# A change to a kernel

A Trainium2 kernel in raw Bass. Each change is traced through the code before it is run; then its result is given, and at the end why.

## The inputs

The reference program's inputs, by name, type and shape:

~~~text
L0_attn_x: float32 [2, 1024, 256]
L0_attn_norm_w: float32 [256]
L0_attn_norm_b: float32 [256]
L0_attn_x_proj_w: float32 [256, 256]
L0_attn_dt_proj_w: float32 [256, 128]
L0_attn_dt_proj_b: float32 [256]
L0_attn_A_log: float32 [256, 64]
L0_attn_D_param: float32 [256]
L0_attn_out_proj_w: float32 [256, 256]
L0_ffn_gate_w: float32 [64, 256]
L0_ffn_gate_bias: float32 [64]
L0_ffn_w_up_shared: float32 [256, 512]
L0_ffn_w_down_shared: float32 [512, 256]
L0_ffn_w1_experts: float32 [64, 256, 128]
L0_ffn_w2_experts: float32 [64, 128, 256]
~~~

## The kernel

This version passes the check below. Parts that the changes do not touch are left out, as marked.

~~~python
import numpy as np
import concourse.bass as bass
from concourse import mybir
from contextlib import ExitStack
P = 128
T = 2048
NBATCH = 2
L = T // NBATCH
D = 256
N = 64
RANK = 128
PERIOD = 64
EXPERTS, TOPK, GROUPS, TOPG = 64, 6, 8, 4
INTER, SHARED = 128, 512
SCALE = 2.5
EPS = 1e-5
BIG = 1e30
TT = T // P
BLK = 8
CH = D // BLK
PAIRS = CH // 2
SL = NBATCH * PAIRS
GRP = 8
PRE = 1
NPRE = PRE * SL
LATE = (BLK - 1) * SL + 7
COMB = 2
ON_PE = 4
EARLY = 16
MBUF = 3
NPAIR = 80
SLOTS = SL // 2 * (BLK - 1 - PRE)
REST = 14
FIRST = 2
DEFER = 0
NMT = 2 * NPAIR
NXT = NMT
DLEAD, GLEAD, ULEAD = 2, 4, 3
SUB = 4
NPK = 4
NGS = 4
GSLEAD = 8
YPART = {1: (0, 6), 3: (6, 11), 5: (11, 16)}
assert LATE == (BLK - 1) * SL + GSLEAD - 1 and NMT >= (T * TOPK + EXPERTS * (P - 1)) // P
PARTS = 3
ROWS = PARTS * 2 * SUB
RING = 18
def state_space_and_experts(nc, x, xprojT, dtT, vecs, A_l, outT, gateT, gbias, w_up, w_down, w_exp, out):
    f32, bf16 = mybir.dt.float32, mybir.dt.bfloat16
    i32, u32 = mybir.dt.int32, mybir.dt.uint32
    ALU, ACT, AX = mybir.AluOpType, mybir.ActivationFunctionType, mybir.AxisListType
    ctx = ExitStack()
    with ctx:
        def sb(name, shape, dt=f32):
            return ctx.enter_context(nc.sbuf_tensor(name, shape, dt))
        def sem(name):
            return ctx.enter_context(nc.semaphore(name))
        pk_d = nc.dram_tensor("pk_d", (NBATCH * D // (2 * SUB), P, 512), bf16, kind="Internal").ap()
        xg_d = nc.dram_tensor("xg_d", (NXT * P, D), f32, kind="Internal").ap()
        xs_d = nc.dram_tensor("xs_d", (T, D), f32, kind="Internal").ap()
        yg_d = nc.dram_tensor("yg_d", (NMT * P, D), f32, kind="Internal").ap()
        g_d = nc.dram_tensor("g_d", (D, NBATCH, L), f32, kind="Internal").ap()
        ys_d = nc.dram_tensor("ys_d", (D, NBATCH, L), f32, kind="Internal").ap()
        map_d = nc.dram_tensor("map_d", (2 * P, 1), u32, kind="Internal").ap()
        X = sb("X", [P, TT, D])
        XN = sb("XN", [P, TT, D])
        xnT = sb("xnT", [P, 2, T])
        vec = sb("vec", [P, 2, 4])
        wn = sb("wn", [P, TT, TOPK])
        slot = sb("slot", [P, TOPK, TT], i32)
        emap = sb("emap", [1, 2 * P], u32)
        ident = sb("ident", [P, P])
# ... lines 73 to 75 left out
        CB = sb("CB", [P, NBATCH, PERIOD, 32])
        H = sb("H", [P, 2 * GRP, L])
        U = sb("U", [P, 4, L])
        GS = sb("GS", [P, 2, L])
        PK = sb("PK", [P, NPK, 512], bf16)
        sel = sb("sel", [P, SUB, P], bf16)
        YS = sb("YS", [P, 2, P])
        XG = sb("XG", [P, MBUF, 2, D])
        WE = sb("WE", [P, MBUF, 2, 2 * INTER + D])
        W1 = WE[:, :, :, 0:2 * INTER].rearrange("p a u (k i) -> p a u k i", k=2)
        W2 = WE[:, :, :, 2 * INTER:]
        XT = sb("XT", [P, 2, 2, P])
        RL = sb("RL", [P, 2, P])
        AS = sb("AS", [P, 2, P])
        YO = sb("YO", [P, MBUF, 2, D])
        ps = ctx.enter_context(nc.psum_tensor("ps", [P, 8, 512], f32))
# ... lines 92 to 102 left out
        l_t = [H[:, 8, :], H[:, 10, :]]
        prt3 = [flat(GS[:, :, :]), flat(H[:, 11:13, :])]
        prt = [flat(H[:, 9:10, :]), YO[:, 0:2, :, :].rearrange("p m u d -> p (m u d)").bitcast(bf16)
               .rearrange("p (a t) -> p a t", t=L)]
        gslot = [X[:, 4 * n:4 * n + 4, :].rearrange("p a d -> p (a d)") for n in range(NGS)]
        wup = WE[:, 0, :, :]
        wdn = WE[:, 1, :, :].rearrange("p u (k m) -> p (u k) m", k=2)
        hid = [WE[:, 2, 0, :], WE[:, 2, 1, :], XG[:, 0, :, :].rearrange("p u d -> p (u d)"),
               XG[:, 1, :, :].rearrange("p u d -> p (u d)")]
        scaled = [XT[:, u, k, :] for u in range(2) for k in range(2)] + [RL[:, 0, :], RL[:, 1, :], AS[:, 0, :], AS[:, 1, :]]
        wo = sb("wo", [P, 2, D])
        dwo = sb("dwo", [P, 2, D])
        yT = X[:, :, :].rearrange("p a d -> p (a d)").rearrange("p (h b t) -> p h b t", h=2, b=NBATCH)
        sc = U[:, 2, :]
        scb = U[:, 0, :]
        ra = U[:, 1, :]
        rb = H[:, 7, :]
        OH = [H[:, 8 + k // 2, k % 2 * 512:(k % 2 + 1) * 512].bitcast(bf16) for k in range(TOPK)]
        pos = H[:, 11, :]
# ... lines 122 to 144 left out
        x_again = sem("x_again")
# ... lines 146 to 213 left out
        comb = sem("comb")
        scaled_ident = sem("scaled_ident")
        rows_summed = sem("rows_summed")
# ... lines 217 to 227 left out
        s_mo = [sem(f"moe_stored{b}") for b in range(MBUF)]
        s_y = [sem(f"y_{k}_loaded") for k in ("first_half", "second_half", "last_block", "last_groups")]
        s_g = [sem(f"rows_gathered{b}") for b in range(RING)]
        s_os = [sem(f"out_stored{b}") for b in range(2)]
        def row(n):
            n %= RING
            return WE[:, n // 4, n % 4 // 2, n % 2 * D:(n % 2 + 1) * D] if n < 12 else XG[:, (n - 12) // 2, n % 2, :]
        def at_least_0(value):
            return max(value, 0) if isinstance(value, int) else value
        def vector_tile(i):
            return i < NPRE or i >= LATE or i % 4 == 3
        def on_gpsimd(it, c):
            return not vector_tile(it * SL + c) if isinstance(it, int) else c % 4 != 3
        def by_gpsimd(it, c):
            if isinstance(it, int):
                return sum(not vector_tile(i) for i in range(it * SL + c))
            return (it - PRE) * (SL // 4 * 3) + c // 4 * 3 + min(c % 4, 3)
        def by_vector(it, c):
            if isinstance(it, int):
                return sum(vector_tile(i) for i in range(it * SL + c))
            return NPRE + (it - PRE) * (SL // 4) + c // 4
        def by_dma(it, c):
            if isinstance(it, int):
                return sum(not vector_tile(i) and i % 2 == 0 for i in range(it * SL + c))
            return (it - PRE) * (SL // 2) + (c + 1) // 2
        def by_act(it, c):
            if isinstance(it, int):
                return sum(not vector_tile(i) and i % 4 == 1 for i in range(it * SL + c))
            return (it - PRE) * (SL // 4) + (c + 2) // 4
        def dma_slot(c):
            return c // 2 % NGS
        def act_slot(c):
            return c // 4 % 2
        def g_rows_dma(it, c):
            return on_gpsimd(it, c) and c % 2 == 0
        def g_copy_act(it, c):
            return on_gpsimd(it, c) and c % 4 == 1
        def two_g(it, c):
            return isinstance(it, int) and (it * SL + c < NPRE or it * SL + c >= LATE)
        def half_g(it, c):
            return not two_g(it, c) and not on_gpsimd(it, c)
        def a_tile(c):
            return ps[:, 2 * (c % 2):2 * (c % 2) + 2, :].rearrange("p a c -> p (a c)")
        def copy_step(i, k):
            return {(NPRE + 1, 0): 28, (NPRE + 1, 1): 29, (NPRE + 5, 0): 30}.get((i, k), i - 8 + 2 * k)
        def copies(it, s):
            n = it * SL + s if isinstance(it, int) else 3 * SL + s
            return [(k, i - n + s) for i in range(n, n + 10) for k in range(2)
                    if NPRE <= i < LATE and i % 4 == 1 and copy_step(i, k) == n]
        def beyond(it, c):
            return isinstance(it, int) and it * SL + c >= BLK * SL
        PAIR_SLOT = [n for n in range(FIRST, SLOTS - 2) if (n - FIRST) % REST != REST - 1][:NPAIR]
        assert len(PAIR_SLOT) == NPAIR
        def pair_in(n):
            return PAIR_SLOT.index(n) if n in PAIR_SLOT else None
        def pairs_until(n):
            return sum(a <= n for a in PAIR_SLOT)
        def rows_in(s):
            return [((s - COMB) // 2, ON_PE // 2 * (s % 2) + k) for k in range(ON_PE // 2)] if COMB <= s < COMB + 2 * TT else []
        def sums(t):
            return ps[:, 6, 0:D]
        def added(t, k):
            return 3 * t + k - ON_PE + 1
        block = ctx.enter_context(nc.Block())
        JOBS = ([(kind, 2 * g + h, who) for g in range(4) for kind, who in (("xn2T", "dve"), ("xnT", "act")) for h in range(2)]
                + [("dpre", q, "act") for q in range(3)] + [("dt", q, "dve") for q in range(2)]
                + [("dpre", 3, "act")] + [("dt", q, "dve") for q in range(2, 4)]
                + [("logit", q, "act") for q in range(2)] + [("B", q, "act") for q in range(4)]
                + [("C", q, "dve") for q in range(2)]
                + [("prefix", q, "act") for q in range(4)] + [("dt", q, "dve") for q in range(4, 8)])
        JN = {(k, q): n for n, (k, q, _) in enumerate(JOBS)}
        def bank_user(n):
            return n - 8 if n < 36 else n - 4
        def job_bank(n):
            return n % 8 if n < 36 else n - 36
        assert JN["prefix", 0] == 32 and JN["dt", 4] == 36 and [job_bank(JN["B", q]) for q in (2, 3)] == [4, 5]
        SH_FIRST, SH_LAST = 12, 24
        def shared_bank(step):
            return 4 + step % 2 if step < SH_LAST else 6
        def evac_no(n):
            return sum(1 for _, _, c in JOBS[:n + 1] if c == JOBS[n][2])
        @block.sync
        def _(sp):
# ... lines 311 to 325 left out
            def store_zeros(first, last):
                for c in range(first, last):
                    sp.dma_start(zr[:, 8 * c:8 * c + 8, :], zeros).then_inc(zeros_stored, 16)
# ... lines 329 to 334 left out
            def load_rates(block_no, b):
                sp.dma_start(Acur[:, b, :], Aneg[:, bass.ds(block_no * PAIRS, PAIRS)]).then_inc(s_acur[b], 16)
            def load_sub(block_no, q):
                sub = q // (PAIRS // SUB) * (D // (2 * SUB)) + q % (PAIRS // SUB)
                sp.dma_start(PK[:, q % NPK, :],
                             pk_d[bass.ds(block_no * (PAIRS // SUB) + sub, 1)].rearrange("s (c r) t -> (s r) c t", r=16))\
                    .then_inc(s_pk[q % NPK], 16)
            def load_g(block_no, c):
                b, pair = c // PAIRS % NBATCH, c % PAIRS
                for d2 in (1, 0):
                    sp.dma_start(gslot[dma_slot(c)][d2 * N:(d2 + 1) * N, :],
                                 g_d[bass.ds(block_no * CH + 2 * pair + d2, 1), b, :].broadcast_to((N, L)))\
                        .then_inc(s_gs[dma_slot(c)], 16)
# ... lines 348 to 384 left out
            def load_inputs(p):
                sp.dma_start(XG[:, p % MBUF, :, :],
                             xg_d[p * 2 * P:(p + 1) * 2 * P, :].rearrange("(u p) d -> p u d", p=P))\
                    .then_inc(s_mx[p % MBUF], 16)
            def experts_of(p):
                return [sp.value_load(emap[0:1, bass.ds(p * 2 + u, 1)], min_val=0, max_val=EXPERTS - 1)
                        for u in range(2)]
            def load_weights(es, p):
                for u in range(2):
                    sp.dma_start(WE[:, p % MBUF, u, :],
                                 w_exp[bass.ds(es[u], 1)].rearrange("e p n -> (e p) n")).then_inc(s_we[p % MBUF], 16)
            def store_group(F, blk, s):
                par = s // GRP % 2
                sp.wait_ge(y_evac, F + 1)
                b, half = (s // PAIRS), (s // GRP) % 2
                for d2 in range(2):
                    dst = ys_d.rearrange("(k w g q) b (r c) -> k w b q r g c", k=BLK, w=2, q=2, r=PERIOD)
                    dst = dst[bass.ds(blk, 1), half, b, d2].rearrange("k r g c -> (k r) g c")
                    src = YS[d2:P - 1 + d2:2, par, :].rearrange("r (g c) -> r g c", g=GRP)
                    sp.dma_start(dst, src).then_inc(s_ys[par], 16)
            def body(it, moe):
                for s in range(SL):
                    if it == 0 and s == 20:
                        sp.wait_ge(sh_copied, TT)
                        sp.dma_start(xs_d.rearrange("(k p) d -> p k d", p=P), X[:, :, :]).then_inc(xs_stored, 16)
                    if it == BLK - 2 and s == 0:
                        sp.dma_start(XN[:, :, :], xs_d.rearrange("(k p) d -> p k d", p=P)).then_inc(x_again, 16)
                    if it == PRE and s == 2 * FIRST - 4:
                        sp.wait_ge(scattered, 16 * TT * TOPK)
                        for p in range(MBUF):
                            load_inputs(p)
                            load_weights(experts_of(p), p)
                    if s % PAIRS == 0:
                        if not beyond(it, s + PAIRS):
                            sp.wait_ge(scan_done, it * SL + s)
                            load_rates(it + s // PAIRS, 1 - s // PAIRS)
                    if s % SUB == 0:
                        q = s // SUB + NPK - 1
                        if not beyond(it, q * SUB):
                            sp.wait_ge(dt_bcast, it * SL + (q - NPK + 1) * SUB + 1)
                            load_sub(it + q // (SL // SUB), q % (SL // SUB))
                    c = s + GSLEAD
                    if not beyond(it, c) and g_rows_dma(it, c):
                        n = by_gpsimd(it, c - 2 * NGS)
                        sp.wait_ge(xs_stored, 16)
                        if not isinstance(n, int) or it * SL + c - 2 * NGS >= NPRE:
                            sp.wait_ge(u_pool, n + 3)
                        load_g(it + c // SL, c % SL)
                    if s % GRP == GRP - 1:
                        F = it * 4 + s // GRP - 1
                        if not (isinstance(F, int) and F < 0):
                            ps_, pblk = ((s - GRP), it) if s >= GRP else (s - GRP + SL, it - 1)
                            store_group(F, pblk, ps_)
                    if it == BLK - 1 and s == 2 * GRP - 1:
                        sp.wait_ge(u_pool, by_gpsimd(BLK, 0) + 2)
                        for par in range(2):
                            sp.wait_ge(s_ys[par], 32 * ((BLK - 1) * 2))
                        sp.dma_start(yT[:, 0, :, :], ys_d[0:P, :, :]).then_inc(s_y[0], 16)
                        sp.dma_start(yT[0:P - CH, 1, :, :], ys_d[P:D - CH, :, :]).then_inc(s_y[1], 16)
                    if it == BLK - 1 and s == 26:
                        for par in range(2):
                            sp.wait_ge(s_ys[par], 32 * (BLK * 2 - 1))
                        sp.dma_start(yT[P - CH:, 1, 0, :], ys_d[D - CH:D, 0, :]).then_inc(s_y[2], 16)
                    if moe and s % 2 == 1:
                        n = (it - PRE) * (SL // 2) + s // 2
                        done, taken = pair_in(n - 2), pair_in(n)
                        if done is not None and done + MBUF < NPAIR:
                            es = experts_of(done + MBUF)
                            sp.wait_ge(moe_L2, done + 2)
                            load_weights(es, done + MBUF)
                        if taken is not None and taken + MBUF < NPAIR:
                            sp.wait_ge(moe_T, taken + 1)
                            load_inputs(taken + MBUF)
                        if done is not None:
                            sp.wait_ge(moe_out, done + 3)
                            sp.dma_start(yg_d[done * 2 * P:(done + 1) * 2 * P, :].rearrange("(u p) d -> p u d", p=P),
                                         YO[:, done % MBUF, :, :]).then_inc(s_mo[done % MBUF], 16)
            for it in range(PRE):
                body(it, False)
# ... lines 464 to 471 left out
            for k in range(TT):
                sp.wait_ge(out_ready, k + 1)
                sp.dma_start(out[k * P:(k + 1) * P, :], XN[:, k, :]).then_inc(s_os[k % 2], 16)
            for par in range(2):
                sp.wait_ge(s_os[par], 16 * TT // 2)
            for par in range(MBUF):
                sp.wait_ge(s_mo[par], 16 + 16 * len(range(par, NPAIR, MBUF)))
                sp.wait_ge(s_mx[par], 16 * len(range(par, NPAIR, MBUF)))
                sp.wait_ge(s_we[par], 32 * len(range(par, NPAIR, MBUF)))
        @block.gpsimd
        def _(pool):
            nc.gpsimd.memset(CB[:, :, :, :], 0.0).then_inc(zero_set, 1)
            nc.gpsimd.memset(ident[:, :], 0.0).then_inc(pchain, 1)
            nc.gpsimd.memset(sel[:, :, :], 0.0).then_inc(pchain, 1)
            pool.wait_ge(pchain, 1)
            nc.gpsimd.affine_select(out=ident[:, :], in_=ident[:, :], compare_op=ALU.not_equal, fill=1.0,
                                    base=0, pattern=[[-1, P]], channel_multiplier=1).then_inc(consts, 1)
# ... lines 489 to 494 left out
            for par in range(MBUF):
                nc.gpsimd.memset(YS[:, 0, 3 + par:4 + par], 0.0).then_inc(s_mo[par], 16)
            nc.gpsimd.iota(iota_e, pattern=[[1, EXPERTS]], base=0, channel_multiplier=0,
                           allow_small_or_imprecise_dtypes=True).then_inc(consts, 1)
            nc.gpsimd.iota(pid, pattern=[[P, 2]], base=0, channel_multiplier=1,
                           allow_small_or_imprecise_dtypes=True).then_inc(consts, 1)
            pool.wait_ge(pchain, 4)
            tv = tri.rearrange("p (g h) -> p g h", g=GROUPS)
            nc.gpsimd.affine_select(out=tv, in_=tv, compare_op=ALU.is_gt, fill=0.0, base=0,
                                    pattern=[[1, GROUPS], [-1, GROUPS]], channel_multiplier=0)\
                .then_inc(consts, 1)
            nc.gpsimd.affine_select(out=ltri, in_=ltri, compare_op=ALU.is_gt, fill=0.0, base=0,
                                    pattern=[[1, P]], channel_multiplier=-1).then_inc(consts, 1)
            pool.wait_ge(consts, 6)
            for a in range(PARTS):
                for g in range(4):
                    pool.wait_ge(sel_ready, 4 * a + g)
                    v = sel[32 * g:32 * g + 32, :, :].rearrange("p j (h n) -> p j h n", h=2)
                    nc.gpsimd.affine_select(out=v, in_=v, compare_op=ALU.not_equal, fill=1.0, base=-2 * SUB * a,
                                            pattern=[[-2, SUB], [-1, 2], [0, N]], channel_multiplier=1)\
                        .then_inc(sel_ready, 1)
            pool.wait_ge(sel_ready, 4 * PARTS)
            def scatter(n):
                k, t = n // TT, n % TT
                pool.indirect_dma_start(xg_d, bass.IndirectOffsetOnAxis(ap=slot[:, k, t:t + 1].bitcast(u32), axis=0),
                                        XN[:, t, :], None).then_inc(scattered, 16)
            def body(it):
                for s in range(SL):
                    c = s + GLEAD
                    if not beyond(it, c) and on_gpsimd(it, c):
                        rows = gslot[dma_slot(c)] if g_rows_dma(it, c) else GS[:, act_slot(c), :]
                        if g_rows_dma(it, c):
                            pool.wait_ge(s_gs[dma_slot(c)], (by_dma(it, c) - dma_slot(c)) * 32 // NGS + 32)
                        else:
                            pool.wait_ge(g_copied, 2 * by_act(it, c) + 2)
                        pool.wait_ge(scan_done, it * SL + c - 3)
                        b = c // PAIRS % NBATCH
                        nc.gpsimd.tensor_tensor(U[:, c % 4, :], rows, B2[:, b * L:(b + 1) * L],
                                                ALU.mult).then_inc(u_pool, 1)
                    i = it * SL + c - NPRE
                    if 0 <= i < 4 * (DEFER // 3) and i % 4 != 2:
                        scatter(TT * TOPK - DEFER + i // 4 * 3 + min(i % 4, 2))
                    n = it * SL + c - (LATE - EARLY)
                    if n == 0:
                        for par in range(MBUF):
                            pool.wait_ge(s_mo[par], 16 + 16 * len(range(par, NPAIR, MBUF)))
                    if 0 <= n < EARLY:
                        gather(n)
            def gather(n):
                t, k = n // TOPK, n % TOPK
                if t >= 3 and k < ON_PE:
                    pool.wait_ge(rows_summed, t - 2)
                elif t >= 3:
                    pool.wait_ge(comb, added(t - 3, k))
                pool.indirect_dma_start(row(n), None, yg_d,
                                        bass.IndirectOffsetOnAxis(ap=slot[:, k, t:t + 1].bitcast(u32), axis=0))\
                    .then_inc(s_g[n % RING], 16)
            def weight(k):
                pool.wait_ge(oh_ready, TOPK)
                if k >= 2:
                    pool.wait_ge(wn_summed, k - 1)
                nc.gpsimd.tensor_tensor(weighted[k % 2], OH[k], sc, ALU.mult).then_inc(oh_sc, 1)
            for k in range(TOPK):
                weight(k)
            pool.wait_ge(slots_ready, 1)
            pool.wait_ge(zeros_stored, 16 * (NXT // 8 + 4))
            for n in range(TT * TOPK - DEFER):
                scatter(n)
# ... lines 563 to 570 left out
        def _(act):
            act.wait_ge(stats_ready, 1)
            nc.scalar.activation(rstd[:, :, :], rtmp[:, :, :], ACT.Sqrt).then_inc(sqrt_ready, 1)
            for t in range(TT):
                act.wait_ge(xn_ready, t + 1)
                nc.scalar.activation(XN2[:, t, :], XN[:, t, :], ACT.Copy, scale=rstd[:, 1, t:t + 1]).then_inc(xn2_ready, 1)
            for q in range(8):
                act.wait_ge(job_done, JN["xnT", q] + 1)
# ... lines 579 to 581 left out
            for q in range(4):
                n = JN["dpre", q]
                act.wait_ge(job_done, n + 1)
                nc.scalar.copy(dpre[:, 512 * q:512 * q + 512], ps[:, job_bank(n), :]).then_inc(act_evac, 1)
            def log_of_one_plus(q):
                act.wait_ge(exp_ready, q + 1)
                if q >= 2:
                    act.wait_ge(g_stored, 16 * 2)
                nc.scalar.activation(l_t[q % 2], e_t[q], ACT.Ln, bias=1.0).then_inc(ln_ready, 1)
            def exp_of(q):
                act.wait_ge(z_ready, q + 1)
                nc.scalar.activation(e_t[q], e_t[q], ACT.Exp).then_inc(exp_ready, 1)
            def first_part(q, kind):
                act.wait_ge(g_done if kind else dt_done, q + 1)
                if q >= 2:
                    act.wait_ge(parts_stored, 16 * 12)
                nc.scalar.copy(prt3[q % 2][:, 2 * kind, :], upper(l_t[q % 2] if kind else z_t[q]))\
                    .then_inc(first_g if kind else first_t, 1)
            def second_part(q, kind):
                act.wait_ge(rest_g if kind else rest_t, q + 1)
                nc.scalar.copy(prt3[q % 2][:, 2 * kind + 1, :], upper(u_t[q % 2] if kind else e_t[q]))\
                    .then_inc(second_g if kind else second_t, 1)
# ... lines 604 to 622 left out
            for q in range(4):
                n = JN["B", q]
                act.wait_ge(job_done, n + 1)
                nc.scalar.copy(B2[:, 512 * q:512 * q + 512], ps[:, job_bank(n), :]).then_inc(act_evac, 1)
            act.wait_ge(wend_in, 16)
            for h in range(2):
                nc.scalar.activation(dwo[:, h, :], wo[:, h, :], ACT.Copy, scale=vec[:, h, 3:4]).then_inc(dwo_ready, 1)
            def shared_steps(first, last):
                for s in range(first, last):
# ... lines 632 to 639 left out
                    else:
                        t = 4 * q + i - 4
                        act.wait_ge(sh_mm, t + 1)
                        nc.scalar.copy(X[:, t, :], bank[:, 0:D]).then_inc(sh_copied, 1)
            shared_steps(0, SH_FIRST)
            for q in range(4):
                n = JN["prefix", q]
                act.wait_ge(job_done, n + 1)
                dst = pos if q < 2 else tot
                nc.scalar.copy(dst[:, 512 * (q % 2):512 * (q % 2) + 512], ps[:, job_bank(n), :]).then_inc(act_evac, 1)
            shared_steps(SH_FIRST, 20)
            exp_of(2)
# ... lines 652 to 666 left out
            def decay(it, c):
                b, pair = c // PAIRS % NBATCH, c % PAIRS
                if pair == 0:
                    act.wait_ge(s_acur[b], (it + c // SL + 1) * 16)
                act.wait_ge(dt_bcast, it * SL + c + 1)
                nc.scalar.activation(a_tile(c), a_tile(c), ACT.Exp, scale=Acur[:, b, pair:pair + 1]).then_inc(a_ready, 1)
            def turn(h, b, first, last):
                yv = yT[:, h, b, :].rearrange("p (r c) -> p c r", r=PERIOD)[:, first:last, :]
                zv = xnT[:, h, b * L:(b + 1) * L].rearrange("p (c r) -> p c r", r=PERIOD)[:, first:last, :]
                nc.scalar.copy(zv, yv).then_inc(y_turned, 1)
            def scale_ident(m):
                t, k = m // ON_PE, m % ON_PE
                if m == 0:
                    act.wait_ge(consts, 1)
                    act.wait_ge(slots_ready, 1)
                if t >= 2:
                    act.wait_ge(rows_summed, t - 1)
                nc.scalar.activation(scaled[m % len(scaled)], ident[:, :], ACT.Copy, scale=wn[:, t, k:k + 1])\
                    .then_inc(scaled_ident, 1)
            def evac_group(F, par):
                if isinstance(F, int) and F < 0:
                    return
                act.wait_ge(y_filled, F + 1)
                act.wait_ge(s_ys[par], at_least_0((F - par) * 16))
                nc.scalar.copy(YS[:, par, :], ps[:, 7, 0:P]).then_inc(y_evac, 1)
            def body(it, moe):
                for s in range(SL):
                    if not beyond(it, s + DLEAD):
                        decay(it, s + DLEAD)
                    if it == 0 and s % 2 == 1 and SH_LAST + s // 2 < 2 * TT:
                        shared_steps(SH_LAST + s // 2, SH_LAST + s // 2 + 1)
                    i = s // 2
                    n = (it - PRE) * (SL // 2) + i
                    done, middle, taken = ((pair_in(n - k) if moe and s % 2 == 0 else None) for k in (2, 1, 0))
                    if done is not None:
                        outputs(done)
                    if middle is not None:
                        m = middle + 1
                        act.wait_ge(moe_L1, m)
                        nc.scalar.activation(RL[:, :, :], ps[:, 4, 0:2 * P].rearrange("p (u t) -> p u t", u=2), ACT.Relu)\
                            .then_inc(moe_relu, 1)
                        act.wait_ge(moe_relu, m)
                        act.wait_ge(moe_L2, m)
                        nc.scalar.activation(AS[:, :, :], RL[:, :, :], ACT.Square).then_inc(moe_sq, 1)
                    if taken is not None:
                        act.wait_ge(moe_T, taken + 1)
                        nc.scalar.copy(XT[:, :, :, :].rearrange("p u k t -> p (u k t)"), ps[:, 6, :]).then_inc(moe_xT, 1)
                    for k, c in copies(it, s):
                        act.wait_ge(ga_bcast, 2 * by_act(it, c) + k + 1)
                        if k == 0 and not (isinstance(it, int) and it * SL + c - 8 < NPRE):
                            act.wait_ge(u_pool, by_gpsimd(it, c - 8) + 3)
                        nc.scalar.copy(GS[:, act_slot(c), 512 * k:512 * k + 512], ps[:, 5, :]).then_inc(g_copied, 1)
                    if it == BLK - 1 and s in (20, 21):
                        if s == 20:
                            act.wait_ge(s_y[0], 16)
                        turn(0, s - 20, 0, PERIOD // 4)
                    if it == BLK - 1 and s == SL - 1:
                        act.wait_ge(s_y[1], 16)
                        act.wait_ge(s_y[2], 16)
                        turn(1, 0, 0, PERIOD // 4)
                    if it == BLK - 1:
                        for t, k in rows_in(s + 1):
                            scale_ident(t * ON_PE + k)
                    if s % GRP == 5:
                        evac_group(it * 4 + s // GRP - 1, (s // GRP - 1) % 2)
            def outputs(p):
                act.wait_ge(moe_L2, p + 2)
                act.wait_ge(s_mo[p % MBUF], p // MBUF * 16 + 16)
                nc.scalar.copy(YO[:, p % MBUF, :, :].rearrange("p u d -> p (u d)"), ps[:, 6, :]).then_inc(moe_out, 1)
            for c in range(DLEAD):
                decay(0, c)
            for it in range(PRE):
                body(it, False)
            for it in range(PRE, BLK - 1):
                body(it, True)
            body(BLK - 1, False)
            for t, k in rows_in(SL + 1):
                scale_ident(t * ON_PE + k)
            evac_group(BLK * 4 - 1, 1)
            act.wait_ge(s_y[3], 32)
            for c in (0, 8):
                turn(1, 1, c, c + 8)
        @block.vector
        def _(dve):
            count = [0]
            def link(ins):
                count[0] += 1
                ins.then_inc(chain, 1)
                dve.wait_ge(chain, count[0])
            V = nc.vector
# ... lines 757 to 767 left out
            link(V.tensor_tensor(nwt[:, 0, :], nwt[:, 0, :], mv[:, :, 1], ALU.mult))
            V.tensor_scalar(rtmp[:, 1, :], nwt[:, 0, :], EPS, None, ALU.add).then_inc(stats_ready, 1)
            dve.wait_ge(sqrt_ready, 1)
            link(V.reciprocal(rstd[:, :, :], rstd[:, :, :]))
# ... lines 772 to 775 left out
            for k in range(TT):
                V.tensor_scalar(XN[:, k, :], X[:, k, :], mv[:, k, 0:1], rstd[:, 0, k:k + 1],
                                ALU.subtract, ALU.mult).then_inc(xn_ready, 1)
            dve.wait_ge(w_in, 80)
            for q in range(8):
# ... lines 781 to 783 left out
                V.tensor_scalar(xn2T[:, h, 512 * g4:512 * g4 + 512], ps[:, job_bank(n), :], vec[:, h, 0:1], vec[:, h, 1:2],
                                ALU.mult, ALU.add).then_inc(dve_evac, 1)
            def steps_of_two(h):
                two = (2 * h, 2 * h + 1)
                for q in two:
# ... lines 789 to 796 left out
                    dve.wait_ge(dve_evac, evac_no(n))
                    V.scalar_tensor_tensor(e_t[q], z_t[q], -1.0, z_t[q], ALU.mult, ALU.min).then_inc(z_ready, 1)
                for q in two:
                    b = q % 2
# ... lines 801 to 811 left out
                for q in two:
                    b = q % 2
                    V.tensor_tensor(l_t[b], z_t[q], xn2T[:, h, b * L:(b + 1) * L], ALU.mult).then_inc(g_done, 1)
                for q in two:
                    V.tensor_tensor(e_t[q], z_t[q], upper(z_t[q]), ALU.subtract).then_inc(rest_t, 1)
# ... lines 817 to 842 left out
            dve.wait_ge(a_exp, 1)
            V.tensor_scalar(Aneg[:, 0:P], Aneg[:, 0:P], -1.0, None, ALU.mult).then_inc(aneg_ready, 1)
            V.memset(Aneg[:, P:], 0.0).then_inc(aneg_ready, 1)
            bc8 = lambda a: a.unsqueeze(2).broadcast_to((P, P, 8))
# ... lines 847 to 883 left out
            for k in range(TOPK):
                dve.wait_ge(oh_sc, k + 1)
                V.tensor_reduce(wn[:, :, k], t64(weighted[k % 2]), AX.X, ALU.add).then_inc(wn_summed, 1)
            dve.wait_ge(wn_summed, TOPK)
            wsum = small[:, 640:656]
            link(V.tensor_reduce(wsum, wn[:, :, :], AX.X, ALU.add))
# ... lines 890 to 918 left out
            def summed(k, src):
                return V.tensor_reduce(rc[:, 256 + 16 * k:272 + 16 * k], t64(src), AX.X, ALU.add)
# ... lines 921 to 936 left out
            def product(it, c, k):
                b = c // PAIRS % NBATCH
                if two_g(it, c):
                    dve.wait_ge(g_bcast, 2 * by_vector(it, c) + 2)
                    V.tensor_tensor(U[:, c % 4, :].rearrange("p (a c) -> p a c", a=2), ps[:, 4:6, :],
                                    B2[:, b * L:(b + 1) * L].rearrange("p (a c) -> p a c", a=2), ALU.mult)\
                        .then_inc(g_used, 2)
                else:
                    dve.wait_ge(g_bcast, 2 * by_vector(it, c) + k + 1)
                    V.tensor_tensor(U[:, c % 4, 512 * k:512 * k + 512], ps[:, 4, :],
                                    B2[:, b * L + 512 * k:b * L + 512 * k + 512], ALU.mult).then_inc(g_used, 1)
            def scan(it, s):
                i = it * SL + s
# ... lines 950 to 961 left out
                V.tensor_tensor_scan(H[:, (s // GRP % 2) * GRP + s % GRP, :],
                                     a_tile(s), U[:, s % 4, :], 0.0, ALU.mult, ALU.add).then_inc(scan_done, 1)
            def body(it, moe):
                for s in range(SL):
                    scan(it, s)
                    if not beyond(it, s + 1) and half_g(it, s + 1):
                        product(it, s + 1, 1)
                    if not beyond(it, s + ULEAD) and not on_gpsimd(it, s + ULEAD):
                        product(it, s + ULEAD, 0)
                    if it == BLK - 1:
                        two_of_a_row_block(s)
            def combine(t, k):
                n = t * TOPK + k
                dve.wait_ge(s_g[n % RING], 16 * (n // RING + 1))
                if t == 0 and k == ON_PE:
                    dve.wait_ge(x_again, 16)
                else:
                    dve.wait_ge(comb, added(t, k) - 1)
                V.scalar_tensor_tensor(XN[:, t, :], row(n), wn[:, t, k:k + 1], XN[:, t, :], ALU.mult, ALU.add)\
                    .then_inc(comb, 1)
            def two_of_a_row_block(s):
                t = (s - COMB) // 2
                if COMB <= s < COMB + 2 * TT:
                    if t and s % 2 == 0:
                        add_sum(t - 1)
                    combine(t, ON_PE + s % 2)
            def add_sum(t):
                dve.wait_ge(rows_summed, t + 1)
                dve.wait_ge(comb, 3 * t + 2)
                V.tensor_tensor(XN[:, t, :], sums(t), XN[:, t, :], ALU.add).then_inc(comb, 1)
            for c in range(ULEAD):
                if c == 2:
                    dve.wait_ge(second_t, 3)
                product(0, c, 0)
            dve.wait_ge(first_t, 3)
            for it in range(PRE):
                body(it, False)
            for it in range(PRE, BLK - 1):
                body(it, True)
            body(BLK - 1, False)
            for s in (SL, SL + 1):
                two_of_a_row_block(s)
            add_sum(TT - 1)
            dve.wait_ge(comb, 3 * TT)
            for t in range(TT):
                dve.wait_ge(fin_mm, t + 1)
                V.tensor_tensor(XN[:, t, :], ps[:, t % 7, 0:D], XN[:, t, :], ALU.add)\
                    .then_inc(out_ready, 1)
        @block.tensor
        def _(pe):
            mm = nc.tensor.matmul
            def shared_step(s):
                q, i = s // 8, s % 8
# ... lines 1015 to 1042 left out
            for n, (kind, q, _) in enumerate(JOBS):
# ... lines 1044 to 1087 left out
                else:
                    if q == 0:
                        pe.wait_ge(oh_ready, TOPK)
                        pe.wait_ge(consts, 6)
                    for k in range(TOPK):
# ... lines 1093 to 1112 left out
            def parts_for(it, c):
                q = c // SUB
                pe.wait_ge(s_pk[q % NPK], (it * (SL // SUB // NPK) + q // NPK + 1) * 16)
            def spread(g, c, bank):
                return mm(ps[:, bank, :], sel[32 * g:32 * g + ROWS, c % SUB, :],
                          PK[32 * g:32 * g + ROWS, c // SUB % NPK, :], start=True, stop=True)
            def bcast_dt(it, c):
                parts_for(it, c)
                pe.wait_ge(scan_done, at_least_0(it * SL + c - 1))
                spread(0, c, 2 * (c % 2))
                spread(1, c, 2 * (c % 2) + 1).then_inc(dt_bcast, 1)
            def bcast_g(it, c, k):
                v = by_vector(it, c)
                parts_for(it, c)
                if two_g(it, c):
                    pe.wait_ge(g_used, 2 * v)
                    if it * SL + c >= LATE:
                        pe.wait_ge(moe_relu, NPAIR)
                        pe.wait_ge(g_copied, 2 * by_act(BLK, 0))
                    spread(2, c, 4)
# ... lines 1133 to 1136 left out
            def bcast_ga(it, c, k):
                a = by_act(it, c)
                parts_for(it, c)
                if isinstance(it, int) and it * SL + c == NPRE + 1:
                    pe.wait_ge(g_used, 2 * NPRE)
                if k or not isinstance(a, int) or a:
                    pe.wait_ge(g_copied, 2 * a + k)
                spread(2 + k, c, 5).then_inc(ga_bcast, 1)
            def body(it, moe):
                for s in range(SL):
                    i = s // 2
                    n = (it - PRE) * (SL // 2) + i
                    done, middle, taken = ((pair_in(n - k) if moe and s % 2 == 0 else None) for k in (2, 1, 0))
                    if not beyond(it, s + DLEAD):
                        bcast_dt(it, s + DLEAD)
                    for k, c in ((1, s + 2), (0, s + GLEAD)):
                        if not beyond(it, c) and half_g(it, c):
                            if moe and pairs_until(n - 1):
                                pe.wait_ge(moe_relu, pairs_until(n - 1))
                            elif isinstance(it, int) and it == BLK - 1:
                                pe.wait_ge(moe_relu, NPAIR)
                            bcast_g(it, c, k)
                    if s % 2 == 1:
                        for k, c in copies(it, s):
                            bcast_ga(it, c, k)
                    if done is not None:
                        second_layer(done, pairs_until(n - 1))
                    if middle is not None:
                        c = s + 3 - s % 4
                        pe.wait_ge(g_used, 2 * by_vector(it, c) + 1 + s % 4 // 2)
                        pe.wait_ge(moe_xT, middle + 1)
                        pe.wait_ge(s_we[middle % MBUF], middle // MBUF * 32 + 32)
                        for u in range(2):
                            for k in range(2):
                                ins = mm(ps[:, 4, u * P:(u + 1) * P], W1[:, middle % MBUF, u, k, :], XT[:, u, k, :],
                                         start=(k == 0), stop=(k == 1))
                        ins.then_inc(moe_L1, 1)
                    if taken is not None:
                        pe.wait_ge(s_mx[taken % MBUF], taken // MBUF * 16 + 16)
                        pe.wait_ge(moe_out, pairs_until(n - 2) + 2)
                        for k in range(4):
                            ins = nc.tensor.transpose(ps[:, 6, k * P:(k + 1) * P],
                                                      XG[:, taken % MBUF, k // 2, k % 2 * P:(k % 2 + 1) * P], ident[:, :])
                        ins.then_inc(moe_T, 1)
                    F = it * 4 + s // GRP - 1
                    if not (isinstance(F, int) and F < 0) and s % GRP in YPART:
                        y_rows(F, (s // GRP * GRP - GRP) % SL, *YPART[s % GRP])
                    if not beyond(it, s + GLEAD) and two_g(it, s + GLEAD):
                        bcast_g(it, s + GLEAD, 0)
                    if it == 0 and s % 2 == 0 and SH_LAST + s // 2 < 2 * TT:
                        shared_step(SH_LAST + s // 2)
                    if it == BLK - 1:
                        for t, k in rows_in(s):
                            add_row(t, k)
                    if s % 2 == 0:
                        for k, c in copies(it, s):
                            bcast_ga(it, c, k)
            def add_row(t, k):
                n = t * TOPK + k
                if n == 0:
                    pe.wait_ge(moe_out, NPAIR + 2)
                if t and k == 0:
                    pe.wait_ge(comb, 3 * t)
                pe.wait_ge(scaled_ident, t * ON_PE + k + 1)
                pe.wait_ge(s_g[n % RING], 16 * (n // RING + 1))
                ins = mm(sums(t), scaled[(t * ON_PE + k) % len(scaled)], row(n), start=(k == 0), stop=(k == ON_PE - 1))
                if k == ON_PE - 1:
                    ins.then_inc(rows_summed, 1)
            def second_layer(p, copied):
                pe.wait_ge(moe_sq, p + 1)
                pe.wait_ge(moe_xT, copied)
                for u in range(2):
                    ins = mm(ps[:, 6, u * D:(u + 1) * D], AS[:, u, :], W2[:, p % MBUF, u, :], start=True, stop=True)
                ins.then_inc(moe_L2, 1)
            pe.wait_ge(sel_ready, 12)
            bcast_g(0, 0, 0)
# ... lines 1213 to 1221 left out
            def project(t, h):
                return mm(ps[:, t % 7, 0:D], xnT[:, h, t * P:(t + 1) * P], wo[:, h, :], start=(h == 0), stop=(h == 1))
            for s in (SL, SL + 1):
                for t, k in rows_in(s):
                    add_row(t, k)
            y_rows(BLK * 4 - 1, SL - GRP, 0, 16)
            pe.wait_ge(g_used, 2 * by_vector(BLK, 0))
            pe.wait_ge(g_copied, 2 * by_act(BLK, 0))
            pe.wait_ge(moe_out, NPAIR + 2)
            pe.wait_ge(y_turned, 3)
            for t in range(TT // 2):
                pe.wait_ge(out_ready, at_least_0(t - 6))
                if t == 6:
                    pe.wait_ge(comb, 3 * TT)
                project(t, 0)
                project(t, 1).then_inc(fin_mm, 1)
            for t in range(TT // 2, TT - 1):
                pe.wait_ge(out_ready, t - 6)
                project(t, 0)
            for t in range(TT // 2, TT - 1):
                pe.wait_ge(y_turned, 4 + t // 12)
                project(t, 1).then_inc(fin_mm, 1)
            pe.wait_ge(out_ready, TT - 7)
            project(TT - 1, 0)
            project(TT - 1, 1).then_inc(fin_mm, 1)
def kernel(**inputs):
# ... lines 1248 to 1252 left out
    def rows(m):
        return m.reshape(2, P, -1).transpose(1, 0, 2)
# ... lines 1255 to 1270 left out
    args = [nc.dram_tensor(k, v.shape, mybir.dt.from_np(v.dtype), kind="ExternalInput").ap() for k, v in arrays.items()]
    args.append(nc.dram_tensor("out_dram", (T, D), mybir.dt.float32, kind="ExternalOutput").ap())
# ... lines 1273 to 1276 left out
~~~

## The check

Each version is built for the chip and then run in the instruction-level simulator with its race detector on. The run must end, and the outputs must be finite and agree with the reference within bounds. A version can fail by a data race, a semaphore race, a deadlock, NaN or inf, wrong values, a read of memory that it has not written, or a refusal by the build. The simulator fills memory that was never written with NaN and refuses most reads of bytes that still belong to an earlier tile.

## Change 1, to the kernel above

~~~diff
--- before.py
+++ after.py
@@ -25,7 +25,6 @@
 NPRE = PRE * SL
 LATE = (BLK - 1) * SL + 7
 COMB = 2
-ON_PE = 4
 EARLY = 16
 MBUF = 3
 NPAIR = 80
@@ -109,7 +108,8 @@
         wdn = WE[:, 1, :, :].rearrange("p u (k m) -> p (u k) m", k=2)
         hid = [WE[:, 2, 0, :], WE[:, 2, 1, :], XG[:, 0, :, :].rearrange("p u d -> p (u d)"),
                XG[:, 1, :, :].rearrange("p u d -> p (u d)")]
-        scaled = [XT[:, u, k, :] for u in range(2) for k in range(2)] + [RL[:, 0, :], RL[:, 1, :], AS[:, 0, :], AS[:, 1, :]]
+        scaled = [XT[:, u, k, :] for u in range(2) for k in range(2)] + [RL[:, 0, :], RL[:, 1, :], AS[:, 0, :], AS[:, 1, :]]\
+            + [YO[:, 0, u, k * P:(k + 1) * P] for u in range(2) for k in range(2)]
         wo = sb("wo", [P, 2, D])
         dwo = sb("dwo", [P, 2, D])
         yT = X[:, :, :].rearrange("p a d -> p (a d)").rearrange("p (h b t) -> p h b t", h=2, b=NBATCH)
@@ -283,11 +283,12 @@
         def pairs_until(n):
             return sum(a <= n for a in PAIR_SLOT)
         def rows_in(s):
-            return [((s - COMB) // 2, ON_PE // 2 * (s % 2) + k) for k in range(ON_PE // 2)] if COMB <= s < COMB + 2 * TT else []
+            return [((s - COMB) // 2, TOPK // 2 * (s % 2) + k) for k in range(TOPK // 2)] if COMB <= s < COMB + 2 * TT else []
         def sums(t):
             return ps[:, 6, 0:D]
-        def added(t, k):
-            return 3 * t + k - ON_PE + 1
+        def rows_summed_in(s):
+            t = (s - COMB) // 2 - 1
+            return t if 0 <= t < TT and s % 2 == 0 else None
         block = ctx.enter_context(nc.Block())
         JOBS = ([(kind, 2 * g + h, who) for g in range(4) for kind, who in (("xn2T", "dve"), ("xnT", "act")) for h in range(2)]
                 + [("dpre", q, "act") for q in range(3)] + [("dt", q, "dve") for q in range(2)]
@@ -542,10 +543,8 @@
                         gather(n)
             def gather(n):
                 t, k = n // TOPK, n % TOPK
-                if t >= 3 and k < ON_PE:
+                if t >= 3:
                     pool.wait_ge(rows_summed, t - 2)
-                elif t >= 3:
-                    pool.wait_ge(comb, added(t - 3, k))
                 pool.indirect_dma_start(row(n), None, yg_d,
                                         bass.IndirectOffsetOnAxis(ap=slot[:, k, t:t + 1].bitcast(u32), axis=0))\
                     .then_inc(s_g[n % RING], 16)
@@ -675,14 +674,19 @@
                 zv = xnT[:, h, b * L:(b + 1) * L].rearrange("p (c r) -> p c r", r=PERIOD)[:, first:last, :]
                 nc.scalar.copy(zv, yv).then_inc(y_turned, 1)
             def scale_ident(m):
-                t, k = m // ON_PE, m % ON_PE
+                t, k = m // TOPK, m % TOPK
                 if m == 0:
                     act.wait_ge(consts, 1)
                     act.wait_ge(slots_ready, 1)
+                if m == 8:
+                    act.wait_ge(s_mo[0], 16 + 16 * len(range(0, NPAIR, MBUF)))
                 if t >= 2:
                     act.wait_ge(rows_summed, t - 1)
                 nc.scalar.activation(scaled[m % len(scaled)], ident[:, :], ACT.Copy, scale=wn[:, t, k:k + 1])\
                     .then_inc(scaled_ident, 1)
+            def keep_sum(t):
+                act.wait_ge(rows_summed, t + 1)
+                nc.scalar.copy(XN[:, t, :], sums(t)).then_inc(comb, 1)
             def evac_group(F, par):
                 if isinstance(F, int) and F < 0:
                     return
@@ -691,6 +695,8 @@
                 nc.scalar.copy(YS[:, par, :], ps[:, 7, 0:P]).then_inc(y_evac, 1)
             def body(it, moe):
                 for s in range(SL):
+                    if it == BLK - 1 and rows_summed_in(s) is not None:
+                        keep_sum(rows_summed_in(s))
                     if not beyond(it, s + DLEAD):
                         decay(it, s + DLEAD)
                     if it == 0 and s % 2 == 1 and SH_LAST + s // 2 < 2 * TT:
@@ -726,7 +732,7 @@
                         turn(1, 0, 0, PERIOD // 4)
                     if it == BLK - 1:
                         for t, k in rows_in(s + 1):
-                            scale_ident(t * ON_PE + k)
+                            scale_ident(t * TOPK + k)
                     if s % GRP == 5:
                         evac_group(it * 4 + s // GRP - 1, (s // GRP - 1) % 2)
             def outputs(p):
@@ -740,9 +746,11 @@
             for it in range(PRE, BLK - 1):
                 body(it, True)
             body(BLK - 1, False)
+            keep_sum(TT - 2)
             for t, k in rows_in(SL + 1):
-                scale_ident(t * ON_PE + k)
+                scale_ident(t * TOPK + k)
             evac_group(BLK * 4 - 1, 1)
+            keep_sum(TT - 1)
             act.wait_ge(s_y[3], 32)
             for c in (0, 8):
                 turn(1, 1, c, c + 8)
@@ -968,27 +976,6 @@
                         product(it, s + 1, 1)
                     if not beyond(it, s + ULEAD) and not on_gpsimd(it, s + ULEAD):
                         product(it, s + ULEAD, 0)
-                    if it == BLK - 1:
-                        two_of_a_row_block(s)
-            def combine(t, k):
-                n = t * TOPK + k
-                dve.wait_ge(s_g[n % RING], 16 * (n // RING + 1))
-                if t == 0 and k == ON_PE:
-                    dve.wait_ge(x_again, 16)
-                else:
-                    dve.wait_ge(comb, added(t, k) - 1)
-                V.scalar_tensor_tensor(XN[:, t, :], row(n), wn[:, t, k:k + 1], XN[:, t, :], ALU.mult, ALU.add)\
-                    .then_inc(comb, 1)
-            def two_of_a_row_block(s):
-                t = (s - COMB) // 2
-                if COMB <= s < COMB + 2 * TT:
-                    if t and s % 2 == 0:
-                        add_sum(t - 1)
-                    combine(t, ON_PE + s % 2)
-            def add_sum(t):
-                dve.wait_ge(rows_summed, t + 1)
-                dve.wait_ge(comb, 3 * t + 2)
-                V.tensor_tensor(XN[:, t, :], sums(t), XN[:, t, :], ALU.add).then_inc(comb, 1)
             for c in range(ULEAD):
                 if c == 2:
                     dve.wait_ge(second_t, 3)
@@ -999,10 +986,7 @@
             for it in range(PRE, BLK - 1):
                 body(it, True)
             body(BLK - 1, False)
-            for s in (SL, SL + 1):
-                two_of_a_row_block(s)
-            add_sum(TT - 1)
-            dve.wait_ge(comb, 3 * TT)
+            dve.wait_ge(comb, TT)
             for t in range(TT):
                 dve.wait_ge(fin_mm, t + 1)
                 V.tensor_tensor(XN[:, t, :], ps[:, t % 7, 0:D], XN[:, t, :], ALU.add)\
@@ -1195,12 +1179,15 @@
                 n = t * TOPK + k
                 if n == 0:
                     pe.wait_ge(moe_out, NPAIR + 2)
-                if t and k == 0:
-                    pe.wait_ge(comb, 3 * t)
-                pe.wait_ge(scaled_ident, t * ON_PE + k + 1)
+                    pe.wait_ge(x_again, 16)
+                if k == 0:
+                    if t:
+                        pe.wait_ge(comb, t)
+                    mm(sums(t), ident[:, :], XN[:, t, :], start=True, stop=False)
+                pe.wait_ge(scaled_ident, n + 1)
                 pe.wait_ge(s_g[n % RING], 16 * (n // RING + 1))
-                ins = mm(sums(t), scaled[(t * ON_PE + k) % len(scaled)], row(n), start=(k == 0), stop=(k == ON_PE - 1))
-                if k == ON_PE - 1:
+                ins = mm(sums(t), scaled[n % len(scaled)], row(n), start=False, stop=(k == TOPK - 1))
+                if k == TOPK - 1:
                     ins.then_inc(rows_summed, 1)
             def second_layer(p, copied):
                 pe.wait_ge(moe_sq, p + 1)
@@ -1232,7 +1219,7 @@
             for t in range(TT // 2):
                 pe.wait_ge(out_ready, at_least_0(t - 6))
                 if t == 6:
-                    pe.wait_ge(comb, 3 * TT)
+                    pe.wait_ge(comb, TT)
                 project(t, 0)
                 project(t, 1).then_inc(fin_mm, 1)
             for t in range(TT // 2, TT - 1):
~~~

### Trace

1. Hunks in order.
- Constant `ON_PE` goes.
- `scaled` grows from 8 to 12 tiles with four 128-column pieces of `YO[:, 0]`.
- `rows_in` yields three k per step. `added` goes, and `rows_summed_in` comes.
- `gather` waits on `rows_summed` for every k.
- `scale_ident` uses TOPK and gains a wait on `s_mo[0]` at m == 8.
- `keep_sum` (ACT, bank 6 to XN, `comb` +1) is new, called at the head of a last-iteration step and twice after the body.
- Vector loses `combine`, `two_of_a_row_block` and `add_sum`. Its final wait becomes `comb` >= TT.
- `add_row` waits `x_again`, adds an identity matmul of XN[:, t] in bank 6, and chains six rows behind it.
- The wait before project 6 becomes `comb` >= TT.

2. Coverage of rows. PAIRS = 16, SL = 32, TT = 16. s=2 gives t=0, k=0..2; s=3 gives t=0, k=3..5; s=16 gives t=7, k=0..2; s=32 and 33 give t=15. PE issues s=2..31 in the body and 32, 33 after it. ACT issues `rows_in(s + 1)`, so 2..32 in the body and 33 after. Each m from 0 to 95 occurs once and in order on both, so `scaled_ident` >= n+1 names the right tile.

3. Is the `scaled` ring reused too early? Twelve tiles hold two t. m=12 (t=2, k=0) writes slot 0, last read by n=0. ACT waits `rows_summed` >= 1, incremented by n=5. PE matmuls complete in program order by the Trainium skill's TensorE page, so all of t=0 has been read. At t=15 the wait is 14, which covers t=13. The reuse is ordered.

4. Who still uses the first contents of these slots? XT and AS are read by PE for pair 79. ACT's `outputs(79)` waits `moe_L2` >= 81 before the last body, and the layer-two matmuls follow the layer-one reads. RL is read by the Square, which increments `moe_sq`; PE waits on that before `moe_L2`. So slots 0..7 are free.

5. Slots 8..11 are YO buffer 0, columns 0:128 and 128:256 for u = 0, 1: four disjoint [128,128] f32 tiles. Their last readers are the stores of pairs 0, 3, ..., 78, which is 27 stores. The memset gives 16 and the stores 432, total 448. The new wait is `16 + 16 * len(range(0, NPAIR, MBUF))` = 448, the full count, at m=8, before 8..11 are written. Those stores are issued by SP in moe bodies: PAIR_SLOT is below 94 and `done` comes two slots later, below 96. So the value is reached and the buffer is quiet. The earlier use of YO as `prt[1]` precedes the pair outputs.

6. Gather ring. RING is 18, three t. n=18 (t=3) overwrites row 0 after `rows_summed` >= 1. n=95 (t=15) waits 13, meaning t=12 is done. Now every row is read only by PE, so one semaphore covers k=4 and 5, which Vector used to read. Gathers beyond 15 are in lines left out. The first tiles do not wait on sums, so PE can begin.

7. XN's new reader: who wrote it? SP loads XN from `xs_d` at it=6, s=0, increment 16. PE waits `x_again` >= 16 at n=0, before the identity matmul. The removed Vector wait on `x_again` has this as its successor. ACT writes XN[:, t] only after `rows_summed` >= t+1, which follows the identity matmul's read and thus the DMA. The identity is symmetric, so `ident.T @ XN` is XN. Operands are f32 in SBUF, the output is 256 f32 columns in one bank, and `ident` already serves f32 transposes on PE.

8. Accumulation flags. Per t the identity matmul has start=True, then six start=False, the last one stop=True. All write ps[:, 6, 0:D] over 128 partitions, so the bits set by the first make the rest add. Does another group open in bank 6 meanwhile? The printed last-iteration writers use 0..3 (dt), 4 and 5 (g), with y evacuated from 7. Bank 6's moe use ended: PE waits `moe_out` >= NPAIR+2 at n=0. The accumulation is intact.

9. Bank 6 collision between ACT's copy and PE? For t=1, PE waits `comb` >= 1 before the identity matmul; ACT increments it on completing `keep_sum(0)`. For t=15 it waits 15. Only ACT now increments `comb`, once per t in order. Project 6 waits for 16, and t=13 in bank 6 waits `out_ready` >= 7. No overlap remains.

10. `keep_sum` calls: s=2 gives -1, none; s=4 gives 0; s=16 gives 6; s=30 gives 13; after the body 14, then 15. Sixteen calls, so `comb` reaches 16 as Vector and PE require.

11. Can the new ACT wait close a cycle? At ACT s=4, `keep_sum(0)` needs n=5 from PE step 3. That row needs `scaled_ident` 6, made at ACT step 2. PE step 3 also issues bcast_dt for c=5, needing `scan_done` 4, thus decay 3 from ACT step 1. Its g broadcast for c=7 needs products through c=3, issued by Vector step 2. At a middle step s=16, PE step 15 needs scan 15 at most, whose decay is ACT step 13, and the product of c=18 at Vector step 15. All lie behind ACT step 16. The y evacuation at s%8 == 5 has its fills in the group's printed steps 1, 3 and 5; ACT's step-5 evacuation follows `keep_sum` only on even steps and needs nothing later. Bodies of y_rows and scan are partly left out and are not altered here.

12. The tail. After the body ACT runs `keep_sum(14)`, needing n=89 from PE s=31, whose scaled tiles came at ACT step 30. PE then does add_row(15,0) with `comb` 15, and (15,3) needs m=93..95, written after `keep_sum(14)`. ACT's last evacuation waits for PE's y_rows, which follows these adds. Then `keep_sum(15)` lets project 6 go. PE's `y_turned` >= 3 is met inside ACT's body (s=20, 21, 31). SP's loads for those turns wait only on earlier y stores. The order is acyclic.

13. The `s_mo[0]` wait at m=8 occurs at ACT s=4, long after the stores are issuable, and SP's remaining pair stores wait on `moe_out` from ACT's finished bodies. It cannot block itself.

14. Final Vector add: XN[:, t] was written by ACT, `comb` >= 16 orders it, and `fin_mm` orders the projection. Values: x plus shared, plus six weighted rows, plus projection, the same terms in f32. wn for k=4, 5 is now read by ACT after `slots_ready`, the same wait that covers k=0..3. The lines computing wn are partly left out; the printed normalising sum takes all k before it.

15. Leftover names: no printed line uses ON_PE or `added`.

16. Weighing: no fault was found. The riskiest new access is ACT's write into YO buffer 0 while yg stores may still read it, closed by `act.wait_ge(s_mo[0], 16 + 16 * len(range(0, NPAIR, MBUF)))`. Next is bank 6 shared by PE and ACT, closed by `pe.wait_ge(comb, t)`. The forecast is that the version passes.

Verdict before the run: it passes the check (chance of passing: 88 in 100).

### Result

The version passed the check. It also gave the right result on a Trainium2 chip.

## Why change 1 passed

A near version failed with a data race:

~~~text
PsumBankConflict: PSUM bank conflict (core 0): Activation READ(ps) and the earlier PE WRITE(ps) both use PSUM bank 6, partitions 0-31, and nothing orders them: the earlier instruction is PE instruction #3602 and engine Activation is only synchronized with PE instructions through #3597.
Prior Instruction I-13772 :  PE Matmult wait:S[rows_gathered7]>=16 out=[dt.float32@ps_set+3328:[[4096, 128], [1, 256]]] in=[dt.float32@WE_set+1792:[[3072, 128], [1, 256]], dt.float32@AS_set+128:[[256, 128], [1, 128]]] start_tensor_calc=False stop_tensor_calc=False tile_size=(128, 128) tile_position=(0, 0) 
[cut]
~~~

From that version to this one:

~~~diff
--- before.py
+++ after.py
@@ -286,5 +286,5 @@
             return [((s - COMB) // 2, TOPK // 2 * (s % 2) + k) for k in range(TOPK // 2)] if COMB <= s < COMB + 2 * TT else []
         def sums(t):
-            return ps[:, 6, t % 2 * D:(t % 2 + 1) * D]
+            return ps[:, 6, 0:D]
         def rows_summed_in(s):
             t = (s - COMB) // 2 - 1
@@ -696,4 +696,6 @@
             def body(it, moe):
                 for s in range(SL):
+                    if it == BLK - 1 and rows_summed_in(s) is not None:
+                        keep_sum(rows_summed_in(s))
                     if not beyond(it, s + DLEAD):
                         decay(it, s + DLEAD)
@@ -732,6 +734,4 @@
                         for t, k in rows_in(s + 1):
                             scale_ident(t * TOPK + k)
-                        if rows_summed_in(s) is not None:
-                            keep_sum(rows_summed_in(s))
                     if s % GRP == 5:
                         evac_group(it * 4 + s // GRP - 1, (s // GRP - 1) % 2)
@@ -747,7 +747,7 @@
                 body(it, True)
             body(BLK - 1, False)
+            keep_sum(TT - 2)
             for t, k in rows_in(SL + 1):
                 scale_ident(t * TOPK + k)
-            keep_sum(TT - 2)
             evac_group(BLK * 4 - 1, 1)
             keep_sum(TT - 1)
@@ -1182,6 +1182,6 @@
                     pe.wait_ge(x_again, 16)
                 if k == 0:
-                    if t >= 2:
-                        pe.wait_ge(comb, t - 1)
+                    if t:
+                        pe.wait_ge(comb, t)
                     mm(sums(t), ident[:, :], XN[:, t, :], start=True, stop=False)
                 pe.wait_ge(scaled_ident, n + 1)
~~~

The easiest place to break is PSUM bank 6, which PE accumulates into and ACT now copies out of in `keep_sum`. In the passing version `sums(t)` is `ps[:, 6, 0:D]` for every t. Before the first matmul of each later block PE runs `pe.wait_ge(comb, t)`. Only `keep_sum`'s completion increments `comb`, so PE cannot write bank 6 for block t until the copy of block t-1 has ended. In the other direction `act.wait_ge(rows_summed, t + 1)` holds the copy until the block's last matmul is complete.

The near version put odd blocks in the other half of the same bank and used `if t >= 2: pe.wait_ge(comb, t - 1)`. Its message names a PE write at ps+3328 = 6*512 + 256, with `rows_gathered7` >= 16 and weights at AS+128. That is n = 7, so t = 1, k = 1, with slot 7 of `scaled`. For t = 1 nothing made PE wait for ACT's copy of block 0: the `scaled_ident` wait covers only tiles that ACT scales before that copy. The ACT read is likely `keep_sum(0)`, on the first half.

The deciding rule is on the Trainium skill's PSUM page and in the message: a conflict goes by bank and quadrant, so disjoint columns do not help. The two chip facts are separate: the passing version gave the right result there, while the near version on a chip is not run.

The trace in hindsight. Step 9 decided it: for t=1 PE waits `comb` >= 1, and only ACT's finished copy raises it. The near version's failure confirms that this is the real risk.

Two false details, neither affecting the result. Step 13: "occurs at ACT s=4"; m = 8 is t = 1, k = 2, which lies in `rows_in(4)`, issued as `rows_in(s + 1)` at ACT s=3. Step 12: SP's loads "wait only on earlier y stores"; the loads for `s_y[0]` and `s_y[1]` also stand behind `sp.wait_ge(u_pool, by_gpsimd(BLK, 0) + 2)`.

Steps 6, 8, 11, 12 and 14 lean partly on left-out lines (later gathers, bcast_g, y_rows, scan, the computing of wn). The result settles the doubts on deadlock and values for this version.

To carry over. When a PSUM accumulator's reader moves to another engine, or the accumulator is split in halves for double buffering, check that a semaphore orders each read against every matmul into the same bank and quadrant, not only into the same columns.
